# A change to a kernel

A Trainium2 kernel in raw Bass. Each change is traced through the code before it is run; then its result is given, and at the end why.

## The inputs

From the reference program:

~~~python
kernel_name = 'mk_flamingo_gated_d4_seqx_r8_2ff7d9'
~~~

The reference program's inputs, by name, type and shape:

~~~text
x: float32 [4, 512, 128]
ctx_1024: float32 [4, 154, 128]
mask_BxSxS2_bf0: bool [4, 512, 154]
g_xattn: float32 [4]
g_ffn: float32 [4]
L0_xattn_ln1_g: float32 [128]
L0_xattn_ln1_b: float32 [128]
L0_xattn_ln2_g: float32 [128]
L0_xattn_ln2_b: float32 [128]
L0_xattn_Wq: float32 [128, 1024]
L0_xattn_Wkv: float32 [128, 2048]
L0_xattn_Wo: float32 [1024, 128]
L0_ffn_gate_w: float32 [8, 128]
L0_ffn_gate_b: float32 [8]
L0_ffn_expert_bias: float32 [8]
L0_ffn_w1: float32 [8, 128, 512]
L0_ffn_b1: float32 [8, 512]
L0_ffn_w2: float32 [8, 512, 128]
L0_ffn_b2: float32 [8, 128]
L1_xattn_Wq: float32 [128, 128]
L1_xattn_bq: float32 [128]
L1_xattn_Wk: float32 [128, 128]
L1_xattn_bk: float32 [128]
L1_xattn_Wv: float32 [128, 128]
L1_xattn_bv: float32 [128]
L1_ffn_in_proj_w: float32 [384, 128]
L1_ffn_in_proj_b: float32 [384]
L1_ffn_out_w: float32 [128, 128]
L1_ffn_out_b: float32 [128]
L1_ffn_ln1_g: float32 [128]
L1_ffn_ln1_b: float32 [128]
L1_ffn_router_w: float32 [8, 128]
L1_ffn_router_b: float32 [8]
L1_ffn_w1: float32 [8, 128, 128]
L1_ffn_b1: float32 [8, 128]
L1_ffn_w2: float32 [8, 128, 128]
L1_ffn_b2: float32 [8, 128]
L1_ffn_ln2_g: float32 [128]
L1_ffn_ln2_b: float32 [128]
L2_xattn_Wq: float32 [128, 128]
L2_xattn_bq: float32 [128]
L2_xattn_Wk: float32 [128, 128]
L2_xattn_bk: float32 [128]
L2_xattn_Wv: float32 [128, 128]
L2_xattn_bv: float32 [128]
L2_xattn_Wo: float32 [128, 128]
L2_xattn_bo: float32 [128]
L2_ffn_w1_w: float32 [512, 128]
L2_ffn_w1_s: float32 [512]
L2_ffn_w2_w: float32 [512, 128]
L2_ffn_w2_s: float32 [512]
L2_ffn_h1_w: float32 [512, 512]
L2_ffn_h1_s: float32 [512]
L2_ffn_h2_w: float32 [512, 512]
L2_ffn_h2_s: float32 [512]
L2_ffn_w3_w: float32 [128, 512]
L2_ffn_w3_s: float32 [128]
L3_xattn_qkv_w: float32 [384, 128]
L3_xattn_qkv_b: float32 [384]
L3_xattn_sa_out_w: float32 [128, 128]
L3_xattn_sa_out_b: float32 [128]
L3_xattn_in_proj_w: float32 [384, 128]
L3_xattn_in_proj_b: float32 [384]
L3_xattn_mha_out_w: float32 [128, 128]
L3_xattn_mha_out_b: float32 [128]
L3_xattn_lin1_w: float32 [512, 128]
L3_xattn_lin1_b: float32 [512]
L3_xattn_lin2_w: float32 [128, 512]
L3_xattn_lin2_b: float32 [128]
L3_xattn_ln1_g: float32 [128]
L3_xattn_ln1_b: float32 [128]
L3_xattn_ln2_g: float32 [128]
L3_xattn_ln2_b: float32 [128]
L3_xattn_ln3_g: float32 [128]
L3_xattn_ln3_b: float32 [128]
L3_ffn_sim_matrix: float32 [128, 16]
L3_ffn_gates: float32 [16]
L3_ffn_q_proj: float32 [16, 128, 64]
L3_ffn_k_proj: float32 [16, 128, 64]
L3_ffn_v_proj: float32 [16, 128, 64]
L3_ffn_o_proj: float32 [16, 64, 128]
~~~

## The kernel

This version passes the check below. Parts that the changes do not touch are left out, as marked.

~~~python
from contextlib import ExitStack
import numpy as np
import concourse.bass as bass
from concourse import mybir
ALU = mybir.AluOpType
ACT = mybir.ActivationFunctionType
F32 = mybir.dt.float32
BF16 = mybir.dt.bfloat16
U8 = mybir.dt.uint8
U16 = mybir.dt.uint16
AX_X = mybir.AxisListType.X
P = 128
BATCH, SEQ, CTX = 4, 512, 154
TOKENS = BATCH * SEQ
TILES = TOKENS // P
QT = SEQ // P
CTX_ROWS = BATCH * CTX
CTX_TILES = -(-CTX_ROWS // P)
CTX_LAST = CTX_ROWS - (CTX_TILES - 1) * P
CTX_REST = CTX - P
BANK = 512
# ... lines 22 to 25 left out
PAIRS = H0 // 2
KEYS0 = SEQ + CTX
KT0 = -(-KEYS0 // P)
EXPERTS, FF = 8, 512
# ... lines 30 to 38 left out
HALF, TERMS = SEQ // 2, 12
# ... lines 40 to 101 left out
    at, out = 0, {}
# ... lines 103 to 106 left out
def constants():
# ... lines 108 to 112 left out
        own = row % WIDE // d == head % per_group
# ... lines 114 to 126 left out
    b["four_eyes"][0:CTX_REST] = np.tile(np.eye(CTX_REST, dtype=np.float32), (1, 4))
    one = np.zeros((P, E3, P), np.float32)
    two = np.zeros((P, E3 // 2, P), np.float32)
    for part in range(3):
# ... lines 131 to 137 left out
SUBS = BATCH * PAIRS * 2 * QT
UNITS = SUBS // 4
GROUPS0 = BATCH * PAIRS
# ... lines 141 to 155 left out
class Kernel:
# ... lines 157 to 178 left out
    def mark(self, name, *key, n=1):
        of = self.family(name)
        self.count[of] = self.count.get(of, 0) + n
        self.times[name] = self.times.get(name, 0) + n
        key = key or (self.times[name],)
        assert self.counting != ((name, *key) in self.value_of), (name, key)
        self.value_of[(name, *key)] = self.count[of]
        return self.s[of]
    def at(self, name, *key):
        return self.s[self.family(name)], 1 if self.counting else self.value_of[(name, *key)]
# ... lines 189 to 191 left out
    def bank(self, pe, k, *event, n=1):
        old = {}
        for i in range(k, k + n):
            if i in self.freed:
                old[self.freed[i]] = True
            self.freed[i] = event
        for name, *key in old:
            pe.wait_ge(*self.at(name, *key))
        return self.psum[:, k * BANK:(k + n) * BANK]
    def bank_of(self, k, width=BANK):
        return self.psum[:, k * BANK:k * BANK + width]
    def sb(self, name, shape, dt=F32):
        return self.ctx.enter_context(self.nc.sbuf_tensor(name, shape, dt))
    def place(self, *shape, dt=F32):
        n = int(np.prod(shape))
        words = n if dt == F32 else -(-n // 2)
        ap = self.work[:, self.work_at:self.work_at + words]
        self.work_at += words
        assert self.work_at <= self.work_words, self.work_at
        if dt != F32:
            ap = ap.bitcast(dt)
        if len(shape) == 2:
            return ap.rearrange("p (a b) -> p a b", a=shape[0])
        if len(shape) == 3:
            return ap.rearrange("p (a b c) -> p a b c", a=shape[0], b=shape[1])
        if len(shape) == 4:
            return ap.rearrange("p (a b c d) -> p a b c d", a=shape[0], b=shape[1], c=shape[2])
        return ap
    def rows_of(self, t, n=QT):
        return slice(QT * t, QT * t + n)
    def cols_of(self, b):
        return slice(b * SEQ, (b + 1) * SEQ)
    def memory(self, const_widths, const_b_widths):
# ... lines 225 to 228 left out
        self.xt = self.sb("xt", [P, TOKENS])
        self.context = self.sb("context", [P, BATCH, 2 * CTX])
        self.room = self.sb("norm_room", [P, 3 * BATCH, ROOM * QT])
        self.pair = self.sb("split", [P, 2, BANK], BF16)
        self.scratch = self.sb("scratch", [P, 4, P])
        self.gates = self.sb("gates", [P, 8])
        self.minus_half = self.sb("minus_half", [P, TILES])
        self.half = self.sb("half", [P, TILES])
# ... lines 237 to 242 stand in the diff
        self.const_b = self.sb("const_b", [P, sum(const_b_widths.values())], BF16)
        rows_at, self.rows_n = _offsets(ROWS)
        self.rows = self.sb("rows", [P, self.rows_n])
# ... lines 246 to 259 left out
        self.ctxn, self.whole = self.place(CTX_TILES, P), self.place(CTX_ROWS)
# ... lines 261 to 263 left out
        self.ctxn_t = self.sb("ctxn_t", [P, CTX_ROWS])
# ... lines 265 to 271 left out
    def load_weights(self, sp, k):
        out, src = self.weight_plan[k]
        sp.dma_start(out, src).then_inc(self.mark(f"dma_weights{k}", n=16), 16)
    def loads(self, sp):
        d, mark = self.dram, self.mark
# ... lines 277 to 283 left out
        sp.dma_start(self.ctx_rows[0:CTX_LAST, full, :], d["ctx"][full * P:CTX_ROWS, :]).then_inc(mark("dma_ctx", n=16), 16)
        self.load_weights(sp, 0)
# ... lines 286 to 293 stand in the diff
    def moments(self, ve, key, src, room, n=QT, r=P):
        stats, mv, var, _ = self.norm_room(room, n)
        for t in range(n):
            i = ve.bn_stats(stats[0:r, t, :], src[0:r, t, :])
# ... lines 298 to 302 left out
    def power(self, po, key, room, n=QT, r=P):
        _, _, var, rstd = self.norm_room(room, n)
        po.wait_ge(*self.at("variance", *key))
        po.tensor_tensor(rstd[0:r, :], var[0:r, :], self.minus_half[0:r, 0:n], ALU.pow).then_inc(self.mark("deviation", *key))
    def scale(self, ve, key, src, dst, room, n=QT, r=P, gain=None, bias=None):
        _, mv, _, rstd = self.norm_room(room, n)
# ... lines 309 to 327 left out
    def turn(self, pe, key, src, bank, norm=None, rows=P):
        if norm is not None:
            pe.wait_ge(*self.at("normed", *norm))
        ps = self.bank(pe, bank, "columns", *key)
        for j in range(src.shape[1]):
            i = pe.transpose(ps[:, j * P:j * P + rows], src[0:rows, j, :], self.eye[0:rows, 0:rows])
        i.then_inc(self.mark("turned", *key))
    def turned(self, ac, key, dst, bank, width=SEQ, scale=None, shift=None):
        ac.wait_ge(*self.at("turned", *key))
        if scale is None:
            ac.activation(dst, self.bank_of(bank, width), ACT.Copy).then_inc(self.mark("columns", *key))
        else:
            ac.activation(dst, self.bank_of(bank, width), ACT.Identity, bias=shift, scale=scale).then_inc(self.mark("columns", *key))
    def follow_turn(self, pe, stage, b, bank=7):
        self.turn(pe, ("follow", stage, b), self.xn[:, self.rows_of(b), :], bank, ("follow", stage, b))
    def follow_turned(self, ac, stage, b, bank=7):
        self.turned(ac, ("follow", stage, b), self.xt[:, self.cols_of(b)], bank)
    def columns(self, eng, stage, b):
        eng.wait_ge(*self.at("columns", "follow", stage, b))
    def products(self, pe, out, left, right, start, stop):
        for n, (a, b) in enumerate(((0, 0), (0, 1), (1, 0))):
            m = pe.matmul(out, left(a), right(b), start=start and n == 0, stop=stop and n == 2)
        return m
    def add_to_x(self, ve, t, psum, gate, row, factor=None, op=ALU.add):
# ... lines 352 to 358 left out
    def one_hot_of_max(self, ve, values, down, top, key, hot, best):
        wide = list(values.shape)
        places = down.unsqueeze(1).to_broadcast(wide)
        ve.wait_ge(*self.own("ve", ve.tensor_reduce(top, values, AX_X, ALU.max)))
        ve.wait_ge(*self.own("ve", ve.tensor_tensor(hot, values, top.unsqueeze(2).to_broadcast(wide), ALU.is_equal)))
        ve.wait_ge(*self.own("ve", ve.tensor_tensor(key, hot, places, ALU.mult)))
        ve.wait_ge(*self.own("ve", ve.tensor_reduce(best, key, AX_X, ALU.max)))
        return ve.tensor_tensor(hot, places, best.unsqueeze(2).to_broadcast(wide), ALU.is_equal)
    def token_products(self, pe, key, bank, weights, n):
        ps = self.bank(pe, bank, "logits", *key)
# ... lines 369 to 371 left out
    def turn_small(self, pe, key, src, n, banks):
        for b in range(BATCH):
            ps = self.bank(pe, banks[b], "small_columns", *key, b)
# ... lines 375 to 377 left out
    def turned_small(self, ac, key, out, n, banks):
        for b in range(BATCH):
            ac.wait_ge(*self.at("small_turned", *key, b))
            ac.activation(out[0:n, self.cols_of(b)], self.bank_of(banks[b])[0:n, :], ACT.Copy).then_inc(self.mark("small_columns", *key, b))
    def image_memory(self):
# ... lines 383 to 389 stand in the diff
        self.inverse = [self.place(4) for _ in range(2)]
# ... lines 391 to 403 stand in the diff
        return out
    def image_late(self, i):
        late = i - 8 * PAIRS - 7
        if late >= 0 and late % (8 * PAIRS) in (0, 2, 4, 6):
            return late // (8 * PAIRS), late % (8 * PAIRS) // 2
        return None
    def image_steps(self):
# ... lines 411 to 416 stand in the diff
        w = self.w[0]
        pe.wait_ge(*self.at("dma_const", 16))
# ... lines 419 to 421 left out
        self.turn(pe, ("ctxn", 0), self.ctxn[:, 0:QT, :], 1)
# ... lines 423 to 426 left out
        for part in range(4):
            self.image_project_pe(pe, 0, part)
# ... lines 429 to 438 stand in the diff
                                         self.spread[back % 2][:, j, :, :].rearrange("p h d -> p (h d)"), self.eye)
                    t.then_inc(self.mark("spread_turned"))
            if 2 <= i < SUBS + 2:
# ... lines 442 to 447 left out
            if self.image_late(i):
                b, t = self.image_late(i)
                pe.wait_ge(*self.at("mixed", 2 * PAIRS * (b + 1)))
                self.bank(pe, 7, "x0", QT * b + t + 1)
                for p in range(PAIRS):
                    m = pe.matmul(self.side[:, 0:P], self.mixed[:, p, t * P:(t + 1) * P], w["wo"][:, p * P:(p + 1) * P],
                                  start=p == 0, stop=p == PAIRS - 1)
                m.then_inc(self.mark("brought"))
# ... lines 456 to 485 stand in the diff
        qt = 2 * (u % 2) + j
# ... lines 487 to 496 left out
    def image_turn_pe(self, pe, i):
# ... lines 498 to 504 stand in the diff
                m = pe.transpose(ps[0:rows, c:c + P], prob[:, t * P:t * P + rows], self.eye)
            m.then_inc(self.mark("turned_a" if bank == 4 else "turned_b"))
# ... lines 507 to 521 stand in the diff
        x, xn = self.x, self.xn
        ve.memset(self.bank_b, 0.0).then_inc(self.mark("clean"))
        ve.wait_ge(*self.at("dma_x0", 16))
        self.moments(ve, ("in", 0, 0), x[:, 0:QT, :], self.in_room(0, 0))
        self.scale(ve, ("in", 0, 0), x[:, 0:QT, :], xn[:, 0:QT, :], self.in_room(0, 0))
        ve.wait_ge(*self.at("normed", "in", 0, 0))
        self.moments(ve, ("in", 0, 1), xn[:, 0:QT, :], self.in_room(0, 1))
        self.scale(ve, ("in", 0, 1), xn[:, 0:QT, :], xn[:, 0:QT, :], self.in_room(0, 1))
        ve.wait_ge(*self.at("dma_ctx", 32))
        a, z = slice(0, QT), slice(QT, QT + 1)
        self.moments(ve, ("ctx", 0), self.ctx_rows[:, a, :], self.ctx_room[0])
# ... lines 533 to 554 stand in the diff
            if 2 <= i < SUBS + 2:
                u, _, _, _, h, j = self.image_sub(i - 2)
                if u >= 2:
# ... lines 558 to 564 stand in the diff
                    ve.wait_ge(*self.at(f"dma_x{b}", 16))
                    self.moments(ve, ("in", b, 0), x[:, rows, :], self.in_room(b, 0))
                elif what == "once_scale":
                    self.scale(ve, ("in", b, 0), x[:, rows, :], xn[:, rows, :], self.in_room(b, 0))
                elif what == "again":
# ... lines 570 to 577 left out
            if self.image_late(i):
                b, t = self.image_late(i)
                if (b, t) == (0, 0):
                    ve.wait_ge(*self.at("gates", 1))
                ve.wait_ge(*self.at("brought", QT * b + t + 1))
# ... lines 583 to 589 stand in the diff
                q = self.q[n % 2]
                ve.wait_ge(*self.at("q_high", 2 * n + 1 + h))
                ve.scalar_tensor_tensor(q[other, h, :], side[own, 0:SEQ], D0 ** -0.5, q[own, h, :], ALU.mult,
                                        ALU.subtract).then_inc(self.mark("q_low"))
            else:
                k, c0, width = self.k[n % 2], (0, SEQ)[part - 1], (SEQ, CTX)[part - 1]
                if part == 1:
                    ve.wait_ge(*self.at("k_high", 4 * n + 1 + h))
                elif h == 0:
# ... lines 599 to 610 stand in the diff
            self.image_keep_ac(ac, 0, part)
        for i in self.image_steps():
            if i < SUBS:
                u, _, _, _, h, j = self.image_sub(i)
                if i >= 4:
                    ac.wait_ge(*self.at("turned_b", i - 3))
                if i % 4 == 0 and u >= 2:
                    ac.wait_ge(*self.at("inverted", u - 1))
# ... lines 619 to 626 stand in the diff
                    ac.wait_ge(*self.at("brought", QT * (b - 1) + 2 * (back % 2) + 2))
                ac.wait_ge(*self.at("spread_turned", back + 1))
                ac.activation(out, self.out_bank[:, 2 * P:4 * P], ACT.Copy).then_inc(self.mark("spread_kept"))
            if 2 <= i < SUBS + 2:
                u, _, _, _, h, j = self.image_sub(i - 2)
                if u >= 2:
# ... lines 633 to 649 stand in the diff
        if part == 0:
            if n >= 2:
                ac.wait_ge(*self.at("scores", 8 * n - 8))
            for h in (0, 1):
                own = slice(64 * h, 64 * h + 64)
                ac.activation(self.q[n % 2][own, h, :], side[own, 0:SEQ], ACT.Copy, scale=D0 ** -0.5).then_inc(self.mark("q_high"))
        elif part in (1, 2):
            c0, width = (0, SEQ)[part - 1], (SEQ, CTX)[part - 1]
            for h in (0, 1):
                own = slice(64 * h, 64 * h + 64)
                ac.activation(self.k[n % 2][own, h, 0, c0:c0 + width], side[own, 0:width], ACT.Copy).then_inc(self.mark("k_high"))
            if part == 2:
# ... lines 662 to 671 stand in the diff
        for k in (0, 1):
# ... lines 673 to 678 stand in the diff
            po.tensor_copy(self.context[:, :, c * CTX:(c + 1) * CTX], by_batch).then_inc(self.mark("context"))
# ... lines 680 to 687 stand in the diff
                by_head = self.inverse[back % 2].rearrange("p (j h) -> p j h", j=2).unsqueeze(3).to_broadcast([P, 2, 2, D0])
                po.tensor_copy(self.spread[back % 2], by_head).then_inc(self.mark("spread"))
            for what, b in self.image_chores(i):
                if what in ("once", "again"):
# ... lines 692 to 701 stand in the diff
                src = self.w[stage][name][:, c * BANK:(c + 1) * BANK]
                po.wait_ge(*self.own("po", po.tensor_copy(self.pair[:, 0, :], src)))
                i = po.tensor_tensor(self.pair[:, 1, :], src, self.pair[:, 0, :], ALU.subtract)
# ... lines 705 to 709 left out
    def image_sp(self, sp):
        self.loads(sp)
        for n in range(GROUPS0):
            for h in (0, 1):
                own, other = slice(64 * h, 64 * h + 64), slice(64 - 64 * h, 128 - 64 * h)
                k = self.k[n % 2]
                sp.wait_ge(*self.at("k_low", 4 * n + 3 + h))
# ... lines 717 to 726 left out
    def experts_pe(self, pe):
        w, xt = self.w[1], self.xt1
# ... lines 729 to 732 left out
        def up(k):
# ... lines 734 to 736 left out
            for f in range(FT):
                at = x * FF + f * P
                bank = self.bank(pe, (FT * k + f) % 5, "whole1", k, f)
                self.products(pe, bank, lambda part: w1[:, at // BANK, part, at % BANK:at % BANK + P],
                              lambda part: xt[:, part, self.cols_of(b)], True, True).then_inc(self.mark("up1", k, f))
# ... lines 742 to 781 left out
    def experts_ac(self, ac):
# ... lines 783 to 785 left out
        for k in range(BATCH * EXPERTS):
# ... lines 787 to 789 left out
            for f in range(FT):
# ... lines 791 to 796 left out
                ac.activation(self.whole1[n % 3], bank, ACT.Relu, bias=col).then_inc(self.mark("whole1", k, f))
# ... lines 798 to 804 left out
    def experts_ve(self, ve):
# ... lines 806 to 809 left out
        def lows(k):
            h = self.hidden1[k % 2]
            for f in range(FT):
                ve.wait_ge(*self.at("whole1", k, f))
                ve.tensor_tensor(h[:, 1, f, :], self.whole1[(FT * k + f) % 3], h[:, 0, f, :],
                                 ALU.subtract).then_inc(self.mark("hidden1", k, f))
# ... lines 816 to 830 left out
        src = self.bank_of(7, TILES * EXPERTS).rearrange("p (t n) -> p t n", t=TILES)
# ... lines 832 to 860 left out
    def experts_po(self, po):
        self.follow_power(po, 0, BATCH - 1)
        for b in range(BATCH - 1):
# ... lines 864 to 870 stand in the diff
        self.probs2 = [self.place(QT, CTX) for _ in range(2)]
        self.probs2_t = [self.place(2, SEQ) for _ in range(2)]
        self.neg2, self.total2, self.inv2 = ([self.place(QT) for _ in range(BATCH)] for _ in range(3))
    def onehead_pe(self, pe):
        w = self.w[2]
        parts = ((0, P), (1, CTX_REST))
# ... lines 877 to 897 left out
        for half in (0, 1):
# ... lines 899 to 901 left out
            m.then_inc(self.mark("keys2", half))
        for b in range(BATCH):
# ... lines 904 to 907 left out
            pe.matmul(bank, w["wq"], self.xt[:, self.cols_of(b)], start=True, stop=True).then_inc(self.mark("queries2", b))
# ... lines 909 to 929 left out
    def onehead_ac(self, ac):
# ... lines 931 to 933 left out
        for half in (0, 1):
            ac.wait_ge(*self.at("keys2", half))
            ac.activation(self.k2[:, 2 * half * CTX:2 * (half + 1) * CTX], self.bank_of(4 + half, 2 * CTX), ACT.Identity,
                          bias=w["bk"]).then_inc(self.mark("keyed2", half))
        for b in range(BATCH):
            if b == BATCH - 1:
                self.follow_turned(ac, 1, b)
            if b % 2:
                ac.wait_ge(*self.at("queries2", b))
                ac.activation(self.q2[:, self.cols_of(b)], self.bank_of(b), ACT.Identity, bias=w["bq"]).then_inc(self.mark("queried2_b", b))
        for b in range(BATCH + 1):
            if b < BATCH:
# ... lines 946 to 948 left out
                for t in range(QT):
                    if t % 2 == 0:
                        ac.wait_ge(*self.at("most2", b, t // 2))
                    src = self.bank_of(2 * (b % 2) + t // 2)[:, t % 2 * CTX:(t % 2 + 1) * CTX]
# ... lines 953 to 961 left out
    def onehead_ve(self, ve):
# ... lines 963 to 975 left out
        for b in range(BATCH + 1):
            if b < BATCH:
                for g in (0, 1):
                    ve.wait_ge(*self.at("scores2", b, g))
                    src = self.bank_of(2 * (b % 2) + g, 2 * CTX).rearrange("p (t k) -> p t k", t=2)
# ... lines 981 to 1057 left out
        for up, down, (what, b) in self.batch_loop():
# ... lines 1059 to 1078 left out
        ac.activation(self.score3, self.score3, ACT.Exp, scale=8 ** -0.5).then_inc(self.mark("exp3", 0))
# ... lines 1080 to 1088 left out
        for up, down, (what, b) in self.batch_loop():
# ... lines 1090 to 1120 left out
    def batch_ve(self, ve):
# ... lines 1122 to 1129 left out
        part = lambda n: qkv[:, :, n * P:(n + 1) * P]
# ... lines 1131 to 1142 left out
        ve.wait_ge(*self.own("ve", ve.tensor_reduce(most, by_key, AX_X, ALU.max)))
        ve.tensor_tensor(score, score, over(most), ALU.subtract).then_inc(self.mark("relative3"))
        ve.wait_ge(*self.at("exp3", 0))
        ve.wait_ge(*self.own("ve", ve.tensor_reduce(total, by_key, AX_X, ALU.add)))
        ve.wait_ge(*self.own("ve", ve.reciprocal(total, total)))
        ve.wait_ge(*self.own("ve", ve.tensor_tensor(score, score, over(total), ALU.mult)))
# ... lines 1149 to 1171 left out
        src = self.bank_of(6, TILES * EXPERTS).rearrange("p (t n) -> p t n", t=TILES)
        ve.tensor_tensor(probs, src, row["L1_ffn_router_b"].unsqueeze(1).to_broadcast(wide), ALU.add).then_inc(self.mark("logits", 3))
        ve.wait_ge(*self.at("logits", 3))
        ve.wait_ge(*self.own("ve", ve.tensor_reduce(self.top3, probs, AX_X, ALU.max)))
        ve.tensor_tensor(probs, probs, per_token(self.top3), ALU.subtract).then_inc(self.mark("centred3"))
        ve.wait_ge(*self.at("exp3", 1))
        ve.wait_ge(*self.own("ve", ve.tensor_reduce(self.mass3, probs, AX_X, ALU.add)))
        ve.wait_ge(*self.own("ve", ve.reciprocal(self.mass3, self.mass3)))
        ve.wait_ge(*self.own("ve", ve.tensor_tensor(probs, probs, per_token(self.mass3), ALU.mult)))
        i = self.one_hot_of_max(ve, probs, self.c["down8"], self.top3, self.key3a, hot, key1)
        ve.wait_ge(*self.own("ve", i))
        ve.wait_ge(*self.own("ve", ve.scalar_tensor_tensor(probs, hot, -4.0, probs, ALU.mult, ALU.add)))
        i = self.one_hot_of_max(ve, probs, self.c["down8"], self.top3, self.key3b, self.hot3b, key2)
        ve.wait_ge(*self.own("ve", i))
        ve.wait_ge(*self.own("ve", ve.tensor_tensor(key1, key1, key2, ALU.min)))
# ... lines 1187 to 1193 left out
        for up, down, (what, b) in self.batch_loop():
# ... lines 1195 to 1204 left out
        for what in ("measure", "scale"):
            self.batch_close_ve(ve, what, BATCH - 1)
    def batch_heads_ve(self, ve, b):
        rows = self.xn[:, self.rows_of(b), :]
        self.scale(ve, ("heads", b), rows, rows, self.room[:, 2 * BATCH + b, :], gain=self.row["L1_ffn_ln1_g"], bias=self.row["L1_ffn_ln1_b"])
    def batch_close_ve(self, ve, what, b):
        rows = self.xn[:, self.rows_of(b), :]
# ... lines 1212 to 1229 left out
        for up, down, (what, b) in self.batch_loop():
# ... lines 1231 to 1241 left out
        a.keys = [self.place(heads, CTX, dt=BF16) for _ in range(3)]
        a.keys_rest = [self.place(heads, CTX_REST, dt=BF16) for _ in range(3)]
        a.values = [self.place(a.chunks, GROUPS, WIDE) for _ in range(2)]
        a.terms = [self.place(HALF) for _ in range(TERMS)]
        a.exact = [self.place(SEQ) for _ in range(2)]
# ... lines 1247 to 1254 left out
        a.bv_wide, a.bias, a.bq_scaled = self.place(P), self.place(P), self.place(1)
# ... lines 1256 to 1297 left out
        rows = P if c < a.per_group else a.rest
# ... lines 1299 to 1305 left out
        for r, part in enumerate(order):
# ... lines 1307 to 1312 left out
    def context_pe(self, pe, a, brought):
# ... lines 1314 to 1336 left out
        bank = self.bank(pe, 7, "out_bias", s)
        pe.wait_ge(*self.at("bv_wide", s))
        pe.matmul(bank[:, 0:P], a.bv_wide, a.wo, start=True, stop=True).then_inc(self.mark("bv_out", s))
        for what, u, c, g in self.context_items(a):
            b, cols = u // 2, slice(u % 2 * HALF, (u % 2 + 1) * HALF)
# ... lines 1342 to 1408 left out
    def context_ac(self, ac, a):
        s = a.stage
        def query(b):
# ... lines 1412 to 1416 left out
            ac.activation(a.halves[b % 2][:, 0, :], self.bank_of(7), ACT.Identity, bias=a.bq_scaled,
                          scale=a.d ** -0.5).then_inc(self.mark("query_high", s, b))
# ... lines 1419 to 1421 left out
        for n in (0, 1):
            ac.wait_ge(*self.at("key", s, n))
            cols = slice(2 * n * CTX, 2 * (n + 1) * CTX)
# ... lines 1425 to 1428 left out
        for g in range(GROUPS):
            ac.wait_ge(*self.at("key_spread", s, g, 0))
            ac.activation(a.k4[:, g, 0:2 * CTX], self.bank_of((2 * g + 5) % 8, 2 * CTX), ACT.Identity,
                          bias=self.c["ones_at"]).then_inc(self.mark("key_rows_a", s, g))
            rows(0, g, 3 + g)
        for what, u, c, g in self.context_items(a):
            b, cols = u // 2, slice(u % 2 * HALF, (u % 2 + 1) * HALF)
# ... lines 1436 to 1452 left out
    def context_ve(self, ve, a, finish):
        s = a.stage
        for n in (0, 1):
            cols = slice(2 * n * CTX, 2 * (n + 1) * CTX)
# ... lines 1457 to 1465 left out
        for what, u, c, g in self.context_items(a):
# ... lines 1467 to 1485 left out
                ve.wait_ge(*self.own("ve", ve.tensor_copy(out[:, :, 0, :], most)))
# ... lines 1487 to 1553 left out
        _, raw = self.mask(b)
# ... lines 1555 to 1560 left out
    def mask_t_sp(self, sp, a, b):
        raw, src, name = a.mask_raw[b % 2], self.dram["mask_t"], f"dma_mask_t{b % 2}"
# ... lines 1563 to 1616 left out
    def scaled_pe(self, pe):
# ... lines 1618 to 1631 left out
        bank = self.bank(pe, 7, "square5", 1)
# ... lines 1633 to 1636 left out
        for step, layer, b in self.scaled_layers():
            if layer < 2:
                src = self.gated5[:, b] if layer == 0 else self.hidden5[0][b % 2]
# ... lines 1640 to 1687 left out
        src, out = self.xt[:, self.cols_of(b)], self.xt5[:, :, self.cols_of(b)]
        self.columns(ve, 4, b)
        ve.wait_ge(*self.own("ve", ve.tensor_copy(out[:, 0, :], src)))
# ... lines 1691 to 1716 left out
        ve.wait_ge(*self.own("ve", ve.tensor_scalar(self.square5, self.square5, 1e-12, None, ALU.max)))
# ... lines 1718 to 1720 left out
        ve.wait_ge(*self.own("ve", ve.tensor_scalar(self.gate, self.gate, 1.0, None, ALU.add)))
# ... lines 1722 to 1730 left out
                    ve.wait_ge(*self.own("ve", ve.tensor_copy(h[:, 0, o, :], self.whole5[n % 2])))
# ... lines 1732 to 1805 left out
        for what in ("values", "first"):
# ... lines 1807 to 1819 left out
    def decoder_norm_ve(self, ve, which, b, gain=None):
        rows, room = self.xn[:, self.rows_of(b), :], self.room[:, 2 * BATCH + b, :]
# ... lines 1822 to 1842 left out
        ve.wait_ge(*self.own("ve", ve.tensor_tensor(delta, delta, score, ALU.mult)))
# ... lines 1844 to 1850 left out
            ve.wait_ge(*self.own("ve", ve.tensor_tensor(rows, rows, row["L3_xattn_sa_out_b"].unsqueeze(1).to_broadcast([P, QT, P]), ALU.add)))
# ... lines 1852 to 1874 left out
            ve.wait_ge(*self.own("ve", ve.tensor_tensor(rows, rows, row["L3_xattn_lin2_b"].unsqueeze(1).to_broadcast([P, QT, P]), ALU.add)))
# ... lines 1876 to 1948 left out
        def products(b, x):
            n = E3 * b + x
            z = self.scaled7[n % 4]
            if x == 0:
                self.bank(pe, 4, "projected7_k", b)
            pe.wait_ge(*self.at("scaled7", n))
            pe.matmul(self.bank_of(4), w["qk"][:, x * P:(x + 1) * P], z, start=x == 0, stop=x == E3 - 1)
            if x == 0:
                self.bank(pe, 5, "projected7_v", b)
            o = slice(64 * (x % 2), 64 * (x % 2) + 64)
            pe.matmul(self.bank_of(5)[o, :], w["v"][:, x * D3:(x + 1) * D3], z, start=x < 2, stop=x >= E3 - 2).then_inc(self.mark("products7", n))
# ... lines 1960 to 2057 left out
        ve.wait_ge(*self.own("ve", ve.tensor_scalar(length, length, 1e-12, None, ALU.max)))
# ... lines 2059 to 2062 left out
        ve.wait_ge(*self.own("ve", ve.tensor_tensor(logits, logits, per_token(length), ALU.mult)))
        ve.wait_ge(*self.own("ve", ve.tensor_tensor(logits, logits, self.gate.unsqueeze(1).to_broadcast(wide), ALU.subtract)))
        ve.wait_ge(*self.own("ve", ve.tensor_scalar(active, logits, 0.0, None, ALU.is_gt)))
        ve.wait_ge(*self.own("ve", ve.tensor_reduce(idle, active, AX_X, ALU.add)))
# ... lines 2067 to 2069 left out
        ve.wait_ge(*self.own("ve", ve.scalar_tensor_tensor(rest, self.hot7a, CAUSAL, logits, ALU.mult, ALU.add)))
        i = self.one_hot_of_max(ve, rest, self.c["down16"], self.top7, self.key7, self.hot7b, self.best7)
        ve.wait_ge(*self.own("ve", i))
        ve.wait_ge(*self.own("ve", ve.tensor_tensor(self.hot7a, self.hot7a, self.hot7b, ALU.add)))
        ve.wait_ge(*self.own("ve", ve.tensor_tensor(self.hot7a, self.hot7a, per_token(idle), ALU.mult)))
        ve.wait_ge(*self.own("ve", ve.tensor_tensor(active, active, self.hot7a, ALU.add)))
        ve.wait_ge(*self.own("ve", ve.tensor_scalar(active, active, 1.0, -CAUSAL, ALU.subtract, ALU.mult)))
        ve.wait_ge(*self.own("ve", ve.scalar_tensor_tensor(logits, logits, 0.0, active, ALU.max, ALU.add)))
        ve.wait_ge(*self.own("ve", ve.tensor_reduce(self.top7, logits, AX_X, ALU.max)))
        ve.tensor_tensor(logits, logits, per_token(self.top7), ALU.subtract).then_inc(self.mark("centred7"))
        ve.wait_ge(*self.at("exp7_mix", 1))
        ve.wait_ge(*self.own("ve", ve.tensor_reduce(self.total7, logits, AX_X, ALU.add)))
        ve.wait_ge(*self.own("ve", ve.reciprocal(self.total7, self.total7)))
        ve.tensor_tensor(logits, logits, per_token(self.total7), ALU.mult).then_inc(self.mark("mix7"))
        mix, parts, left = self.mix7_t, self.parts7, self.rest7_t
# ... lines 2085 to 2205 left out
def kernel(**inputs):
# ... lines 2207 to 2222 left out
    for name, a in arrays.items():
        a = np.ascontiguousarray(a)
        feed[f"in_{name}"] = a
        dram[name] = nc.dram_tensor(f"in_{name}", a.shape, mybir.dt.from_np(a.dtype), kind="ExternalInput").ap()
    dram["out"] = nc.dram_tensor("out", (TOKENS, P), F32, kind="ExternalOutput").ap()
# ... lines 2228 to 2230 left out
~~~

## The check

Each version is built for the chip and then run in the instruction-level simulator with its race detector on. The run must end, and the outputs must be finite and agree with the reference within bounds. A version can fail by a data race, a semaphore race, a deadlock, NaN or inf, wrong values, a read of memory that it has not written, or a refusal by the build. The simulator fills memory that was never written with NaN and refuses most reads of bytes that still belong to an earlier tile.

## Change 1, to the kernel above

~~~diff
--- before.py
+++ after.py
@@ -237,6 +237,7 @@
         self.sim, self.gate = self.sb("similarity", [P, E3])[:, :], self.sb("router_gate", [P, E3])[:, :]
         self.slots = {"a": self.sb("weights_a", [P, 4116]), "b": self.sb("weights_b", [P, 8232]),
                       "c": self.sb("weights_c", [P, 3484])}
+        self.later = self.slots["c"]
         self.work_words = 21800
         self.work = self.sb("work", [P, self.work_words])
         self.const = self.sb("const", [P, sum(const_widths.values())])
@@ -286,8 +287,7 @@
         sp.dma_start(self.rows[:, :], d["rows"].to_broadcast([P, self.rows_n])).then_inc(mark("dma_rows", n=16), 16)
         sp.dma_start(self.const_b[:, :].bitcast(U16), d["const_b"]).then_inc(mark("dma_const_b", n=16), 16)
         sp.dma_start(self.small[:, :], d["small"]).then_inc(mark("dma_small", n=16), 16)
-        for k in (1, 2, 3, 4):
-            self.load_weights(sp, k)
+        self.load_weights(sp, 1)
     def norm_room(self, room, n):
         stats, mv = (room[:, a * n:z * n].rearrange("p (t k) -> p t k", t=n) for a, z in ((0, 6), (6, 8)))
         return stats, mv, room[:, 8 * n:9 * n], room[:, 9 * n:10 * n]
@@ -383,7 +383,7 @@
         self.work_at = self.stage0_at
         self.q = [self.place(2, SEQ, dt=BF16) for _ in range(2)]
         self.k = [self.place(2, 2, KEYS0, dt=BF16) for _ in range(2)]
-        self.v = [self.place(KT0, P) for _ in range(3)]
+        self.v = [self.place(KT0, 2, P, dt=BF16) for _ in range(3)]
         self.probs = [self.place(KEYS0) for _ in range(4)]
         self.probs_t = [self.place(2, KT0, 2 * P) for _ in range(2)]
         self.sums = [self.place(4) for _ in range(2)]
@@ -391,13 +391,20 @@
         self.spread = [self.place(2, 2, D0) for _ in range(2)]
         self.neg_max = [self.place(1) for _ in range(4)]
         self.mixed = self.place(PAIRS, SEQ)
+        self.probs_parts = [t.rearrange("p h t n -> p (h t n)").bitcast(BF16).rearrange("p (h t n s) -> p h t n s", h=2, t=KT0, s=2)
+                            for t in self.probs_t]
+        self.weights_low = self.later[:, 0:1536].bitcast(BF16)
+        self.x_parts = [self.later[:, a:a + SEQ].bitcast(BF16).rearrange("p (s n) -> p s n", s=2) for a in (1536, 1536 + SEQ)]
+        self.ctxn_parts = self.later[:, 1536 + 2 * SEQ:1536 + 2 * SEQ + CTX_ROWS].bitcast(BF16).rearrange("p (s n) -> p s n", s=2)
         self.slot = [self.psum[:, 0:2 * BANK], self.psum[:, 2 * BANK:4 * BANK]]
         self.bank_a, self.bank_b = self.psum[:, 4 * BANK:5 * BANK], self.psum[:, 5 * BANK:6 * BANK]
         self.out_bank, self.side = self.psum[:, 6 * BANK:7 * BANK], self.psum[:, 7 * BANK:8 * BANK]
     def image_chores(self, i):
         out = []
-        if 5 <= i < 20:
-            out.append((("once", "once_scale", "again", "again_scale", "columns")[(i - 5) % 5], (i - 5) // 5 + 1))
+        for b in range(1, BATCH):
+            first = 8 * PAIRS * (b - 1) + (5 if b == 1 else 20)
+            if first <= i < first + 5:
+                out.append((("once", "once_scale", "again", "again_scale", "columns")[i - first], b))
         late = i - 8 * PAIRS - 7 - 6
         if late >= 0 and late % (8 * PAIRS) in (1, 2, 4) and late // (8 * PAIRS) < BATCH - 1:
             out.append(({1: "measure", 2: "scale", 4: "follow"}[late % (8 * PAIRS)], late // (8 * PAIRS)))
@@ -411,6 +418,15 @@
         return range(SUBS + 15)
     def image_sub(self, i):
         return i // 4, i // 8, i // 8 // PAIRS, i // 8 % PAIRS, i % 4 // 2, i % 2
+    def image_back(self, i):
+        back, part = i // 4 - 2, i % 4
+        return (back, part) if 0 <= back < UNITS and part < 3 else (None, 0)
+    def image_parts(self, n):
+        w, p = self.w[0], n % PAIRS
+        high = lambda name, at: w[name][:, at:at + P].bitcast(BF16).rearrange("p (n s) -> p n s", s=2)[:, :, 1]
+        low = lambda at: self.weights_low[:, at:at + P]
+        return ((high("wq", p * P), low(p * P)), (high("wkv", p * P), low(1024 + p * P)),
+                (high("wkv", 1024 + p * P), low(2048 + p * P)), self.x_parts[n // PAIRS % 2])
     def in_room(self, b, k):
         return self.once_room[:, 2 * b + k, :]
     def image_pe(self, pe):
@@ -429,10 +445,10 @@
         for i in self.image_steps():
             if i < SUBS:
                 self.image_scores_pe(pe, i)
-            back, part = (i - 3) // 4 - 1, (i - 3) % 4
-            if 0 <= back < UNITS:
-                self.image_weigh_pe(pe, back, ((0, 1), (2, 3), (4,), (5,))[part])
-                if part == 3:
+            back, part = self.image_back(i)
+            if back is not None:
+                self.image_weigh_pe(pe, back, ((0, 1), (2, 3), (4, 5))[part])
+                if part == 2:
                     pe.wait_ge(*self.at("spread", back + 1))
                     for j in (0, 1):
                         t = pe.transpose(self.out_bank[:, (2 + j) * P:(3 + j) * P],
@@ -456,30 +472,30 @@
             if i // 8 + 1 < GROUPS0 and i % 8 in (0, 2, 4, 6):
                 self.image_project_pe(pe, i // 8 + 1, i % 8 // 2)
     def image_project_pe(self, pe, n, part):
-        w, side = self.w[0], self.side
-        b, p = n // PAIRS, n % PAIRS
-        own = slice(p * P, (p + 1) * P)
-        values = w["wkv"][:, 1024 + p * P:1024 + (p + 1) * P]
+        side, b = self.side, n // PAIRS
+        queries, keys, values, x = self.image_parts(n)
         if part == 0:
-            pe.wait_ge(*self.at("columns", "in", b))
+            pe.wait_ge(*self.at("x_low0", b))
+            pe.wait_ge(*self.at("weight_low", n % PAIRS // 4, 0))
             self.bank(pe, 7, "q_low", 2 * n + 2)
-            m = pe.matmul(side[:, 0:SEQ], w["wq"][:, own], self.xt[:, self.cols_of(b)], start=True, stop=True)
+            m = self.products(pe, side, lambda s: queries[s], lambda s: x[:, s, :], True, True)
         elif part == 1:
+            pe.wait_ge(*self.at("weight_low", n % PAIRS // 4, 1))
             self.bank(pe, 7, "k_low", 4 * n + 2)
-            m = pe.matmul(side[:, 0:SEQ], w["wkv"][:, own], self.xt[:, self.cols_of(b)], start=True, stop=True)
+            m = self.products(pe, side, lambda s: keys[s], lambda s: x[:, s, :], True, True)
         elif part == 2:
-            self.bank(pe, 7, "k_low", 4 * n + 4)
+            self.bank(pe, 7, "v_low", 3 * n + 2)
             if n == 0:
-                pe.wait_ge(*self.at("columns", "ctxn", 1))
-            c0 = b * CTX
-            pe.matmul(side[:, 0:CTX], w["wkv"][:, own], self.ctxn_t[:, c0:c0 + CTX], start=True, stop=True)
-            pe.matmul(side[:, 2 * P:3 * P], self.ctxn_t[:, c0:c0 + P], values, start=True, stop=True)
-            m = pe.matmul(side[0:CTX_REST, 3 * P:4 * P], self.ctxn_t[:, c0 + P:c0 + CTX], values, start=True, stop=True)
+                pe.wait_ge(*self.at("ctxn_low", 1))
+            pe.wait_ge(*self.at("weight_low", n % PAIRS // 4, 2))
+            c, c0 = self.ctxn_parts, b * CTX
+            self.products(pe, side[:, 0:CTX], lambda s: keys[s], lambda s: c[:, s, c0:c0 + CTX], True, True)
+            self.products(pe, side[:, 2 * P:3 * P], lambda s: c[:, s, c0:c0 + P], lambda s: values[s], True, True)
+            m = self.products(pe, side[0:CTX_REST, 3 * P:4 * P], lambda s: c[:, s, c0 + P:c0 + CTX], lambda s: values[s], True, True)
         else:
-            self.bank(pe, 7, "v_kept", 3 * n + 3)
+            self.bank(pe, 7, "v_low", 3 * n + 3)
             for t in range(QT):
-                m = pe.matmul(side[:, t * P:(t + 1) * P], self.xt[:, b * SEQ + t * P:b * SEQ + (t + 1) * P], values,
-                              start=True, stop=True)
+                m = self.products(pe, side[:, t * P:(t + 1) * P], lambda s: x[:, s, t * P:(t + 1) * P], lambda s: values[s], True, True)
         m.then_inc(self.mark("projected"))
     def image_scores_pe(self, pe, i):
         u, n, b, p, h, j = self.image_sub(i)
@@ -498,7 +514,7 @@
         prob = self.probs[i % 4]
         pe.wait_ge(*self.at("exp", i + 1))
         for bank, tiles, name in ((4, range(0, 4), "kept_a"), (5, range(4, KT0), "kept_b")):
-            ps = self.bank(pe, bank, name, i + 1)
+            ps = self.bank(pe, bank, *((name, i) if bank == 4 or (i % 4) else ("low_c", i // 4)))
             for t in tiles:
                 rows = min(P, KEYS0 - t * P)
                 c = (t - tiles[0]) * P
@@ -507,15 +523,19 @@
     def image_weigh_pe(self, pe, u, tiles):
         n = u // 2
         if tiles[0] == 0:
-            pe.wait_ge(*self.at("kept_a", 4 * u + 4))
-            pe.wait_ge(*self.at("kept_b", 4 * u + 4))
-            pe.wait_ge(*self.at("v_kept", 3 * n + 3))
+            pe.wait_ge(*self.at("low_a", 4 * u + 3))
+            pe.wait_ge(*self.at("v_low", 3 * n + 3))
             self.bank(pe, 6, "mixed", u + 1)
+        elif tiles[0] == 4:
+            pe.wait_ge(*self.at("low_b", 4 * u + 3))
+            pe.wait_ge(*self.at("low_c", u))
         for t in tiles:
             rows = min(P, KEYS0 - t * P)
-            for h in (0, 1):
-                m = pe.matmul(self.out_bank[64 * h:64 * h + 64, 0:2 * P], self.v[n % 3][0:rows, t, 64 * h:64 * h + 64],
-                              self.probs_t[u % 2][0:rows, h, t, :], start=t == 0, stop=t == KT0 - 1)
+            for which, (of_values, of_probs) in enumerate(((0, 1), (1, 1), (0, 0))):
+                for h in (0, 1):
+                    m = pe.matmul(self.out_bank[64 * h:64 * h + 64, 0:2 * P], self.v[n % 3][0:rows, t, of_values, 64 * h:64 * h + 64],
+                                  self.probs_parts[u % 2][0:rows, h, t, :, of_probs], start=t == 0 and which == 0,
+                                  stop=t == KT0 - 1 and which == 2)
         if tiles[-1] == KT0 - 1:
             m.then_inc(self.mark("weighed"))
     def image_ve(self, ve):
@@ -533,22 +553,22 @@
         self.scale(ve, ("ctx", 0), self.ctx_rows[:, a, :], self.ctxn[:, a, :], self.ctx_room[0])
         self.moments(ve, ("ctx", 1), self.ctx_rows[:, z, :], self.ctx_room[1][:, 0:ROOM], 1, CTX_LAST)
         self.scale(ve, ("ctx", 1), self.ctx_rows[:, z, :], self.ctxn[:, z, :], self.ctx_room[1][:, 0:ROOM], 1, CTX_LAST)
-        for part in (0, 1, 2):
+        for part in range(4):
             self.image_lows_ve(ve, 0, part)
         for i in self.image_steps():
             if i < SUBS:
                 u = i // 4
                 ve.wait_ge(*self.at("scores", i + 1))
                 ve.tensor_reduce(self.neg_max[i % 4], self.slot[i % 2][:, 0:KEYS0], AX_X, ALU.max, negate=True).then_inc(self.mark("max"))
-            if i >= 1 and (i - 1) // 8 + 1 < GROUPS0 and (i - 1) % 8 in (0, 2, 4):
+            if i >= 1 and (i - 1) // 8 + 1 < GROUPS0 and (i - 1) % 8 in (0, 2, 4, 6):
                 self.image_lows_ve(ve, (i - 1) // 8 + 1, (i - 1) % 8 // 2)
-            back, part = (i - 3) // 4 - 1, (i - 3) % 4
-            if 0 <= back < UNITS and part == 0:
+            back, part = self.image_back(i)
+            if back is not None and part == 0:
                 ve.wait_ge(*self.at("exp", 4 * back + 4))
                 if back >= 2:
                     ve.wait_ge(*self.at("spread", back - 1))
                 ve.reciprocal(self.inverse[back % 2], self.sums[back % 2]).then_inc(self.mark("inverted"))
-            if 0 <= back < UNITS and part == 3:
+            if back is not None and part == 2:
                 out = self.mixed[:, back // 2 % PAIRS, back % 2 * 2 * P:(back % 2 + 1) * 2 * P]
                 ve.wait_ge(*self.at("spread_kept", back + 1))
                 ve.tensor_tensor(out, self.out_bank[:, 0:2 * P], out, ALU.mult).then_inc(self.mark("mixed"))
@@ -558,7 +578,12 @@
                     ve.wait_ge(*self.at("weighed", u - 1))
                 ve.wait_ge(*self.at("turned_b", i - 1))
                 ve.tensor_copy(self.probs_t[u % 2][:, h, 4:KT0, j * P:(j + 1) * P],
-                               self.bank_b[:, 0:2 * P].rearrange("p (t n) -> p t n", t=2)).then_inc(self.mark("kept_b"))
+                               self.bank_b[:, 0:2 * P].rearrange("p (t n) -> p t n", t=2)).then_inc(self.mark("kept_b", i - 2))
+                if (h, j) == (0, 0):
+                    ve.wait_ge(*self.at("kept_b", i - 2))
+                    parts = self.probs_parts[u % 2][:, h, 4:KT0, 0:P, :]
+                    ve.tensor_tensor(parts[:, :, :, 0], self.bank_b[:, 0:2 * P].rearrange("p (t n) -> p t n", t=2), parts[:, :, :, 1],
+                                     ALU.subtract).then_inc(self.mark("low_c", u))
             for what, b in self.image_chores(i):
                 rows = self.rows_of(b)
                 if what == "once":
@@ -583,7 +608,12 @@
                 tile = self.x[:, QT * b + t, :]
                 ve.scalar_tensor_tensor(tile, self.side[:, 0:P], self.gates[:, 0:1], tile, ALU.mult, ALU.add).then_inc(self.mark("x0"))
     def image_lows_ve(self, ve, n, part):
-        side = self.side
+        side, v = self.side, self.v[n % 3]
+        if part == 3:
+            ve.wait_ge(*self.at("v_kept", 3 * n + 3))
+            ve.tensor_tensor(v[:, 0:QT, 1, :], side.rearrange("p (t n) -> p t n", t=QT), v[:, 0:QT, 0, :],
+                             ALU.subtract).then_inc(self.mark("v_low"))
+            return
         for h in (0, 1):
             own, other = slice(64 * h, 64 * h + 64), slice(64 - 64 * h, 128 - 64 * h)
             if part == 0:
@@ -599,12 +629,19 @@
                     ve.wait_ge(*self.at("v_kept", 3 * n + 2))
                 ve.tensor_tensor(k[own, h, 1, c0:c0 + width], side[own, 0:width], k[own, h, 0, c0:c0 + width],
                                  ALU.subtract).then_inc(self.mark("k_low"))
+        if part == 2:
+            ve.tensor_tensor(v[:, 4, 1, :], side[:, 2 * P:3 * P], v[:, 4, 0, :], ALU.subtract).then_inc(self.mark("v_low"))
+            ve.tensor_tensor(v[0:CTX_REST, 5, 1, :], side[0:CTX_REST, 3 * P:4 * P], v[0:CTX_REST, 5, 0, :],
+                             ALU.subtract).then_inc(self.mark("v_low"))
     def image_ac(self, ac):
         w = self.w[0]
         ac.wait_ge(*self.at("dma_weights0", 16))
-        self.turned(ac, ("in", 0), self.xt[:, 0:SEQ], 0, SEQ, w["ln2_g"], w["ln2_b"])
+        self.image_columns_ac(ac, 0, 0)
         self.turned(ac, ("ctxn", 0), self.ctxn_t[:, 0:SEQ], 1, SEQ, w["ln1_g"], w["ln1_b"])
         self.turned(ac, ("ctxn", 1), self.ctxn_t[:, SEQ:CTX_ROWS], 2, CTX_LAST, w["ln1_g"], w["ln1_b"])
+        for a, z in ((0, SEQ), (SEQ, CTX_ROWS)):
+            ac.wait_ge(*self.at("columns", "ctxn", int(a > 0)))
+            ac.activation(self.ctxn_parts[:, 0, a:z], self.ctxn_t[:, a:z], ACT.Copy).then_inc(self.mark("ctxn_high", int(a > 0)))
         self.turned(ac, ("ctx", 0), self.whole[:, 0:SEQ], 3)
         self.turned(ac, ("ctx", 1), self.whole[:, SEQ:CTX_ROWS], 6, CTX_LAST)
         for part in range(4):
@@ -619,8 +656,8 @@
                 ac.wait_ge(*self.at("max", i + 1))
                 ac.activation(self.probs[i % 4], self.slot[i % 2][:, 0:KEYS0], ACT.Exp, bias=self.neg_max[i % 4],
                               accum_out=self.sums[u % 2][:, 2 * j + h:2 * j + h + 1]).then_inc(self.mark("exp"))
-            back, part = (i - 3) // 4 - 1, (i - 3) % 4
-            if 0 <= back < UNITS and part == 3:
+            back, part = self.image_back(i)
+            if back is not None and part == 2:
                 out = self.mixed[:, back // 2 % PAIRS, back % 2 * 2 * P:(back % 2 + 1) * 2 * P]
                 b = back // 2 // PAIRS
                 if b >= 1:
@@ -633,17 +670,24 @@
                     ac.wait_ge(*self.at("weighed", u - 1))
                 ac.wait_ge(*self.at("turned_a", i - 1))
                 ac.activation(self.probs_t[u % 2][:, h, 0:4, j * P:(j + 1) * P],
-                              self.bank_a.rearrange("p (t n) -> p t n", t=4), ACT.Copy).then_inc(self.mark("kept_a"))
+                              self.bank_a.rearrange("p (t n) -> p t n", t=4), ACT.Copy).then_inc(self.mark("kept_a", i - 2))
             if i == 4:
                 ac.wait_ge(*self.at("dma_rows", 16))
                 ac.activation(self.gates[:, :], self.rows[:, 0:8], ACT.Tanh).then_inc(self.mark("gates"))
             for what, b in self.image_chores(i):
                 if what == "columns":
-                    self.turned(ac, ("in", b), self.xt[:, self.cols_of(b)], 5, SEQ, w["ln2_g"], w["ln2_b"])
+                    self.image_columns_ac(ac, b, 5)
                 elif what == "follow":
                     self.follow_turned(ac, 0, b, 5)
             if i // 8 + 1 < GROUPS0 and i % 8 in (0, 2, 4, 6):
                 self.image_keep_ac(ac, i // 8 + 1, i % 8 // 2)
+    def image_columns_ac(self, ac, b, bank):
+        w = self.w[0]
+        if b >= 2:
+            ac.wait_ge(*self.at("projected", 4 * PAIRS * (b - 1)))
+        ac.wait_ge(*self.at("turned", "in", b))
+        ac.activation(self.x_parts[b % 2][:, 0, :], self.bank_of(bank), ACT.Identity, bias=w["ln2_b"], scale=w["ln2_g"])
+        self.turned(ac, ("in", b), self.xt[:, self.cols_of(b)], bank, SEQ, w["ln2_g"], w["ln2_b"])
     def image_keep_ac(self, ac, n, part):
         side = self.side
         ac.wait_ge(*self.at("projected", 4 * n + part + 1))
@@ -662,10 +706,10 @@
                 if n >= 3:
                     ac.wait_ge(*self.at("weighed", 2 * n - 4))
                 v = self.v[n % 3]
-                ac.activation(v[:, 4, :], side[:, 2 * P:3 * P], ACT.Copy).then_inc(self.mark("v_kept"))
-                ac.activation(v[0:CTX_REST, 5, :], side[0:CTX_REST, 3 * P:4 * P], ACT.Copy).then_inc(self.mark("v_kept"))
+                ac.activation(v[:, 4, 0, :], side[:, 2 * P:3 * P], ACT.Copy).then_inc(self.mark("v_kept"))
+                ac.activation(v[0:CTX_REST, 5, 0, :], side[0:CTX_REST, 3 * P:4 * P], ACT.Copy).then_inc(self.mark("v_kept"))
         else:
-            ac.activation(self.v[n % 3][:, 0:QT, :], side.rearrange("p (t n) -> p t n", t=QT), ACT.Copy).then_inc(self.mark("v_kept"))
+            ac.activation(self.v[n % 3][:, 0:QT, 0, :], side.rearrange("p (t n) -> p t n", t=QT), ACT.Copy).then_inc(self.mark("v_kept"))
     def image_po(self, po):
         po.memset(self.half[:, :], 0.5)
         po.wait_ge(*self.own("po", po.memset(self.minus_half[:, :], -0.5)))
@@ -673,6 +717,19 @@
             self.power(po, ("in", 0, k), self.in_room(0, k))
         self.power(po, ("ctx", 0), self.ctx_room[0])
         self.power(po, ("ctx", 1), self.ctx_room[1][:, 0:ROOM], 1, CTX_LAST)
+        self.image_x_low_po(po, 0)
+        po.wait_ge(*self.at("dma_weights0", 16))
+        for half in (0, 1):
+            for part, (name, at) in enumerate((("wq", 0), ("wkv", 0), ("wkv", 1024))):
+                at += half * BANK
+                src = self.w[0][name][:, at:at + BANK]
+                po.tensor_tensor(self.weights_low[:, part * 1024 + half * BANK:part * 1024 + (half + 1) * BANK], src,
+                                 src.bitcast(BF16).rearrange("p (n s) -> p n s", s=2)[:, :, 1], ALU.subtract).then_inc(self.mark("weight_low", half, part))
+            if half == 0:
+                for part, (a, z) in enumerate(((0, SEQ), (SEQ, CTX_ROWS))):
+                    po.wait_ge(*self.at("ctxn_high", part))
+                    po.tensor_tensor(self.ctxn_parts[:, 1, a:z], self.ctxn_t[:, a:z], self.ctxn_parts[:, 0, a:z],
+                                     ALU.subtract).then_inc(self.mark("ctxn_low", part))
         po.wait_ge(*self.at("columns", "ctx", 1))
         by_batch = self.whole.rearrange("p (b k) -> p b k", b=BATCH)
         for c in (0, 1):
@@ -680,8 +737,8 @@
         po.wait_ge(*self.at("dma_weights1", 16))
         pieces = self.split_po(po, 1, ("w1", "w2"))
         for i in self.image_steps():
-            back, part = (i - 3) // 4 - 1, (i - 3) % 4
-            if 0 <= back < UNITS and part == 0:
+            back, part = self.image_back(i)
+            if back is not None and part == 0:
                 if back >= 2:
                     po.wait_ge(*self.at("spread_turned", back - 1))
                 po.wait_ge(*self.at("inverted", back + 1))
@@ -692,10 +749,28 @@
                     self.power(po, ("in", b, int(what == "again")), self.in_room(b, int(what == "again")))
                 elif what == "measure":
                     self.follow_power(po, 0, b)
-            if i >= 64 and i % 4 == 3:
+                elif what == "columns":
+                    self.image_x_low_po(po, b)
+            if 3 <= i < SUBS + 3:
+                u, _, _, _, h, j = self.image_sub(i - 3)
+                cols = slice(j * P, (j + 1) * P)
+                po.wait_ge(*self.at("kept_a", i - 3))
+                for tiles, event in (((0, 4), "low_a"), ((4, KT0), "low_b")):
+                    if event == "low_b":
+                        if (h, j) == (0, 0):
+                            continue
+                        po.wait_ge(*self.at("kept_b", i - 3))
+                    exact = self.probs_t[u % 2][:, h, tiles[0]:tiles[1], cols]
+                    parts = self.probs_parts[u % 2][:, h, tiles[0]:tiles[1], cols, :]
+                    po.tensor_tensor(parts[:, :, :, 0], exact, parts[:, :, :, 1], ALU.subtract).then_inc(self.mark(event, i - 3))
+            if i >= 32 and i % 4 == 0:
                 next(pieces, None)
         for _ in pieces:
             pass
+    def image_x_low_po(self, po, b):
+        po.wait_ge(*self.at("columns", "in", b))
+        po.tensor_tensor(self.x_parts[b % 2][:, 1, :], self.xt[:, self.cols_of(b)], self.x_parts[b % 2][:, 0, :],
+                         ALU.subtract).then_inc(self.mark("x_low0", b))
     def split_po(self, po, stage, names):
         for name in names:
             for c in range(self.w[stage][name].shape[1] // BANK):
@@ -864,7 +939,8 @@
             self.follow_power(po, 1, b)
     def experts_sp(self, sp):
         self.barrier(sp, 1)
-        self.load_weights(sp, 7)
+        for k in (2, 3, 4, 7):
+            self.load_weights(sp, k)
     def onehead_memory(self):
         self.work_at = 0
         self.k2, self.q2, self.v2 = self.place(CTX_ROWS), self.place(TOKENS), self.place(2 * BATCH, P)
~~~

### Trace

1. The hunks in order.
   - `later` aliases slot c. Of weights 1 to 4, `loads` now loads only weights 1.
   - `image_memory`: `v` is split into bf16 parts, `probs_parts` views `probs_t`, and `weights_low`, `x_parts` and `ctxn_parts` lie in slot c.
   - `image_chores`: batches 2 and 3 move later. New `image_back` and `image_parts`.
   - PE: projections and weighting use three bf16 products. Bank 7 gains `v_low`, bank 5 gains `low_c`, and `kept_a`/`kept_b` gain keys.
   - VE: `v_low` and `low_c`. AC: `image_columns_ac`, `ctxn_high`, `v` high halves.
   - PO: `weight_low`, `ctxn_low`, `x_low0`, `low_a`, `low_b`. SP: weights 2, 3, 4 load after `barrier(sp, 1)`.

2. Space. `v` was 6*128 = 768 words; now 6*2*128 bf16 = 1536/2 = 768 words. Slot c: 1536 + 1024 + 616 = 3176 of 3484 words. `x_parts` start at 1536 and 2048, `ctxn_parts` at 2560, so nothing overlaps. No SBUF tensor is added.

3. Does slot c belong to anyone else during stage 0? Weights 0 (1024+2048+1024 plus small columns) suit slot a's 4116, and weights 1 (two of 4096) suit b's 8232. Weights 2 to 4 now come after the same barrier that already guards weights 7. The plan and barrier bodies are left out; the printed order of DMA marks stays 2, 3, 4, 7.

4. Startup. PE part 0 waits `x_low0` 0 and `weight_low` (0,0). PO does its powers, then waits `columns in 0`; AC produces that from the first turn, before anything that needs a projection. PO then writes half 0 of three parts and waits `ctxn_high`, which AC marks before `turned ctx`. PE issued those turns before projecting. No cycle. The first projection needing half 1 is n=4, at step 24; PO writes it before its loop.

5. Weight addresses. For p=5: queries low at 640, written by half 1, part 0 (512..1023). Keys 1664 lies in 1536..2047, values 2688 in 2560..3071. `n % PAIRS // 4` = 1 names that half. High is the upper half of each fp32 word, and low is the word minus it.

6. `x_parts` reuse. b=2 writes buffer 0 at chore step 84+4 = 88 after `projected` 32, the last projection of batch 0, issued at step 54. Batch 2's first projection is n=16, at step 120. b=3: chore 152, wait 64 (last at 118), use at 184. PO's low write follows `columns`, and AC's unsignalled high write precedes that marked activation; the Trainium skill gives ScalarE's queue as strict FIFO. Batch 0's follow columns overwrite `xt` only after the whole batch is mixed, which descends from `x_low0`.

7. Bank 7. Part 2 registers `v_low` 3n+2. VE waits `v_kept` 3n+2 before its k lows, then marks `v_low` 3n+1 and 3n+2. Thus AC's reads and VE's k reads precede the release. Part 3 registers 3n+3; AC writes `v` high, VE waits `v_kept` 3n+3 and subtracts. At step 71 PE's late product waits on VE's step-71 low, which VE issues after scores 72; PE issued those earlier in step 71, and VE reaches the low before its `brought` wait. It closes.

8. Banks 4 and 5. Sub s releases bank 4 by `kept_a`, s. For s%4=0 bank 5 is released by `low_c`, s//4; VE marks it after waiting on its own `kept_b`, s, and reading the bank again. Others use `kept_b`, s. The columns turn at step 88 waits for `kept_b` 86, which VE makes at step 88 before chores. No chore at 9, 81, 88 or 152 closes a loop.

9. Does PE read probabilities before their lows exist? Unit u is weighed from i=4u+8. PO makes `low_a` 4u+3 and `low_b` 4u+3 at step 4u+6, and VE makes `low_c` u at 4u+2. Tiles 0 to 3 need only `low_a`; the third part has `tiles[0] == 4` and waits for the other two. PO skips `low_b` just at (0,0), exactly where VE covers tiles 4 and 5. The in-place low write keeps the upper half that its other input reads. Tile 5's rows above 26 hold the cleared bank or finite turned columns, and PE reads only 26 rows.

10. Reuse of `probs_t[u%2]`: at step 4u+2 AC and VE wait `weighed` u-1, that is unit u-2, issued at PE step 4(u-2)+10 = 4u+2 ahead of the marked spread transposes. That weighing needs only old lows. `weighed` follows `low_a`, `low_b` and `low_c`, so PO's accesses are ordered too.

11. The one-step shift. AC at i=4u waits `inverted` u-1, now made by VE in the same step. VE first needs scores 4u+1, which need only older work, then `exp` of unit u-2. AC's wait is met. `v[n%3]`: AC at 8n-4 waits `weighed` 2n-4, issued at 8n-10. Mixed batch 1: back 16 at i=74 waits `brought` 2, issued at 73; back 17 at 78 waits 4, issued at 77. Last back 63 ends at 262 of 271 steps.

12. Accumulation. Each half h has its own quadrants of bank 6; start comes at t=0 and the first term, stop at t=5 and the last. Terms are high·high, low v·high p, high v·low p. Projections complete one group before starting the next in bank 7. The dropped low·low term is near 2^-16, since only one side is truncated. A near-tied expert choice could flip; nothing printed sizes that risk.

13. Legality. PO touches SBUF only: weights, `xt`, `ctxn_t` and `probs_t`. VE reads one PSUM operand per subtraction and writes bf16 to SBUF. Stride-two bf16 operands on PE start at 2-byte multiples, which the Trainium skill's alignment rule allows. PO's low operations work partition by partition, and where a later one rewrites an earlier one's bytes, the waits of steps 6 and 10 order them.

14. No fault is found. The riskiest new access is VE's second read of bank 5 for `low_c`, closed by `("low_c", i // 4)` in the bank's release. Remaining doubt lies in omitted family, barrier and room lines, and in routing sensitivity. The forecast is a pass.

Verdict before the run: it passes the check (chance of passing: 79 in 100).

### Result

The version passed the check. It also gave the right result on a Trainium2 chip.

## Why change 1 passed

A near version deadlocked:

~~~text
DeadlockException: Deadlock detected!
simulate(): machine quiescent with 15 timeline(s) still parked — deadlock:
  Core 0: ACT waits for PE, PE waits for ACT.
  Core 0: ACT is stuck at I-21088 (EventSemaphore, just before kernel.py:687): projected (Sem107) is 12 and must be >= 32. PE I-525 (Matmult, kernel.py:349) would add 1, but comes 30 instructions after I-487, where PE is stuck; 147 more instructions would add to it.
  Core 0: PE is stuck at I-487 (Matmult, kernel.py:519): columns (Sem113) is 6 and must be >= 7. ACT I-21091 (Activation, kernel.py:340) would add 1, but c
~~~

From that version to this one:

~~~diff
--- before.py
+++ after.py
@@ -402,6 +402,8 @@
     def image_chores(self, i):
         out = []
-        if 5 <= i < 20:
-            out.append((("once", "once_scale", "again", "again_scale", "columns")[(i - 5) % 5], (i - 5) // 5 + 1))
+        for b in range(1, BATCH):
+            first = 8 * PAIRS * (b - 1) + (5 if b == 1 else 20)
+            if first <= i < first + 5:
+                out.append((("once", "once_scale", "again", "again_scale", "columns")[i - first], b))
         late = i - 8 * PAIRS - 7 - 6
         if late >= 0 and late % (8 * PAIRS) in (1, 2, 4) and late // (8 * PAIRS) < BATCH - 1:
~~~

The place most easily broken is the reuse of the two `x_parts` buffers for four batches. For b >= 2, `image_columns_ac` executes `ac.wait_ge(*self.at("projected", 4 * PAIRS * (b - 1)))`, so PE must be able to reach the previous user's last projection without anything that AC issues behind that wait.

Here `first = 8 * PAIRS * (b - 1) + (5 if b == 1 else 20)` puts batch 2's columns at step 88 and batch 3's at 152. Projections 32 and 64 are issued at steps 54 and 118, while the new data is first projected at 120 and 184.

The near version kept `if 5 <= i < 20`, which puts batch 2's columns at step 14. By then PE can have made only 4 startup projections, 4 for group 1 and 4 for group 2: the message's 12, against 32. AC parks. PE has registered bank 5 under that chore's `columns` event, and its next turn of probabilities likely needs the bank back; the message shows `columns` at 6, needing 7. Five startup events plus batch 1 make 6. The later projections stand behind PE's stuck instruction, which closes the cycle.

The deciding rule comes from the code and is confirmed by the message: an engine must not wait, ahead of work that its peer needs, for increments that the peer reaches only after that work.

The trace in hindsight. Step 6 decided it: it set the reuse waits of 32 and 64 against their last projections at steps 54 and 118, and against first uses at 120 and 184. Step 8 covered the bank 5 turn at 88. Step 3 rested on the left-out weight plan and barrier, step 4 partly on unprinted PE startup turns, step 8 on the unprinted call of `image_turn_pe`. The pass settles step 12's doubt about near-tied choices for the tested inputs, and step 14's about omitted lines for the simulator's check. The chip result, given separately, was also right.

To carry over. When a double buffer gains a reuse wait inside a fixed step schedule, compute the step at which the peer issues the awaited increment. Confirm that, before that increment, the peer needs nothing that the waiting engine issues behind its wait.
